# A change to a kernel

A Trainium2 kernel in raw Bass. Each change is traced through the code before it is run; then its result is given, and at the end why.

## The inputs

From the reference program:

~~~python
kernel_name = 'mk_rec_standalone_d1_rec_r8_857b22'
~~~

The reference program's inputs, by name, type and shape:

~~~text
r_x: int32 [1024, 100]
L0_rec_W1: float32 [256, 5000]
L0_rec_b1: float32 [256]
L0_rec_W2: float32 [625, 256]
L0_rec_b2: float32 [625]
~~~

## The kernel

This version passes the check below.

~~~python
import concourse.bass as bass
import concourse.mybir as mybir
from contextlib import ExitStack
BATCH, IDS, N_IDS, D, CLASSES = 1024, 100, 5000, 256, 625
P = 128
LO = 128
LO_BITS = 7
HI = -(-N_IDS // LO)
TILE = 128
TILES = BATCH // TILE
BANK = 512
D_HALVES = D // P
CUT = min(CLASSES, BANK)
BANKS_OF_CLASSES = ((0, CUT), (CUT, CLASSES))
COUNT_SLOTS = 3
STEPS = [(burst + lo, burst + hi) for burst in range(0, TILE, 32) for lo, hi in ((0, 11), (11, 22), (22, 32))]
COUNT_STEPS = len(STEPS)
BURSTS = COUNT_STEPS // COUNT_SLOTS
FIRST_BLOCKS = [(0, 32), (32, 64), (64, 96), (96, 128)]
BLOCKS = [(0, 64), (64, 96), (96, 128)]
CHUNKS = 10
CHUNK_HI = HI // CHUNKS
WHOLE_CHUNKS = [9]
HI_BEFORE = [20, 27, 31, 35]
WARM_UP = 14
KEEP_WARM = 8
assert len(HI_BEFORE) == BURSTS and TILES % 2 == 0
assert CHUNK_HI * CHUNKS == HI and 11 * HI <= BANK
def blocks_of(t):
    return FIRST_BLOCKS if t == 0 else BLOCKS
def blocks_until(t, row):
    earlier = sum(len(blocks_of(u)) for u in range(t))
    return earlier + 1 + [lo <= row < hi for lo, hi in blocks_of(t)].index(True)
def recommender(nc, ids, w1, b1, w2, b2, out):
    f32, f32r, bf16, i32 = mybir.dt.float32, mybir.dt.float32r, mybir.dt.bfloat16, mybir.dt.int32
    ALU, ACT = mybir.AluOpType, mybir.ActivationFunctionType
    with ExitStack() as ctx:
        def sb(name, shape, dt):
            return ctx.enter_context(nc.sbuf_tensor(name, shape, dt))
        def sem(name):
            return ctx.enter_context(nc.semaphore(name))
        ids_i = sb("ids_i", [IDS, BATCH], i32)
        lows_i = sb("lows_i", [IDS, BATCH], i32)
        lows = sb("lows", [IDS, BATCH, 2], bf16)
        highs = sb("highs", [IDS, BATCH, 2], bf16)
        digit = sb("digit", [P, LO], bf16)
        hot = sb("hot", [IDS, TILE, LO + HI], bf16)
        bits = sb("bits", [P, 2, HI, TILE], f32r)
        with nc.sbuf_tensor("w1_place", [P, HI, 2, D], f32) as w1_place:
            w1_s = w1_place[:, :, 1, :]
        w_parts = sb("w_parts", [P, HI, 2, D], f32r)
        w2_s = sb("w2_s", [P, D_HALVES, CLASSES], f32)
        b1_s = sb("b1_s", [P, D_HALVES], f32)
        b2_s = sb("b2_s", [P, CLASSES], f32)
        ident = sb("ident", [P, P], f32)
        h_high = sb("h_high", [TILE, D], f32)
        h = sb("h", [TILE, D], f32)
        hT = sb("hT", [P, 2, D_HALVES, TILE], f32)
        y = sb("y", [TILE, 2, CLASSES], f32)
        counts = ctx.enter_context(nc.psum_tensor("counts", [P, COUNT_SLOTS, BANK], f32))
        digit_bank = ctx.enter_context(nc.psum_tensor("digit_bank", [P, BANK], f32))
        digit_psum = digit_bank[:, 0:LO // 2].bitcast(bf16)
        wrap_psum = digit_bank[0:IDS, TILE:2 * TILE]
        id_psum = digit_bank[0:IDS, 2 * TILE:3 * TILE].bitcast(i32)
        low_psum = digit_bank[0:IDS, 3 * TILE:4 * TILE].bitcast(i32)
        acc = ctx.enter_context(nc.psum_tensor("acc", [TILE, 2 * BANK], f32))
        fin = ctx.enter_context(nc.psum_tensor("fin", [P, 2 * BANK], f32))
        fin_last = counts[:, 0:2].rearrange("p x n -> p (x n)")
        hT_psum = [acc[:, half * BANK:half * BANK + D].rearrange("p (c b) -> p c b", c=D_HALVES)
                   for half in range(2)]
        ids_landed = [sem(f"ids_landed{n}") for n in range(2)]
        small_landed = sem("small_landed")
        w_landed = [sem(f"w_landed{c}") for c in range(CHUNKS)]
        const_made = sem("const_made")
        vec_chain = sem("vec_chain")
        digit_in_psum = sem("digit_in_psum")
        digits_int = sem("digits_int")
        lows_first = sem("lows_first")
        highs_first = sem("highs_first")
        digits_ready = sem("digits_ready")
        w_high_ready = sem("w_high_ready")
        w_low_ready = sem("w_low_ready")
        w1_used = sem("w1_used")
        hot_ready = sem("hot_ready")
        counted = sem("counted")
        bits_ready = sem("bits_ready")
        acc_ready = sem("acc_ready")
        h_high_ready = sem("h_high_ready")
        h_ready = sem("h_ready")
        hT_in_psum = sem("hT_in_psum")
        hT_ready = sem("hT_ready")
        fin_ready = sem("fin_ready")
        y_ready = sem("y_ready")
        y_stored = [sem(f"y_stored{half}") for half in range(2)]
        pieces = [(0, TILE), (TILE, BATCH)]
        def rows_of(t):
            return slice(t * TILE, (t + 1) * TILE)
        def chunk(c):
            return slice(c * CHUNK_HI, (c + 1) * CHUNK_HI)
        def widen(copy, to, ints, t):
            return copy(to[:, rows_of(t), :], ints.unsqueeze(2).broadcast_to([IDS, TILE, 2]))
        block = ctx.enter_context(nc.Block())
        @block.sync
        def _(sp):
            for c in range(CHUNKS):
                if c in (0, 4):
                    lo, hi = pieces[c // 4]
                    sp.dma_start(ids_i[:, lo:hi], ids[:, lo:hi]).then_inc(ids_landed[c // 4], 16)
                sp.dma_start(w1_s[:, chunk(c), :], w1[:, chunk(c), :]).then_inc(w_landed[c], 16)
            sp.dma_start(w2_s[:, :, :], w2).then_inc(small_landed, 16)
            sp.dma_start(b1_s[:, :], b1).then_inc(small_landed, 16)
            sp.dma_start(b2_s[:, :], b2.broadcast_to([P, CLASSES])).then_inc(small_landed, 16)
            def store(t, lo=0, hi=CLASSES):
                sp.dma_start(out[rows_of(t), lo:hi], y[:, t % 2, lo:hi]).then_inc(y_stored[t % 2], 16)
            for t in range(TILES - 1):
                sp.wait_ge(y_ready, t + 1)
                store(t)
            sp.wait_ge(y_ready, TILES)
            store(TILES - 1, 0, CUT)
            sp.wait_ge(y_ready, TILES + 1)
            store(TILES - 1, CUT, CLASSES)
            sp.wait_ge(y_stored[0], 16 * (TILES // 2))
            sp.wait_ge(y_stored[1], 16 * (TILES // 2 + 1))
        @block.gpsimd
        def _(pool):
            nc.gpsimd.iota(digit[:, :], pattern=[[1, LO]], base=0, channel_multiplier=0,
                           allow_small_or_imprecise_dtypes=True).then_inc(const_made, 1)
            nc.gpsimd.memset(ident[:, :], 0.0).then_inc(const_made, 1)
            pool.wait_ge(const_made, 2)
            nc.gpsimd.affine_select(out=ident[:, :], in_=ident[:, :], compare_op=ALU.not_equal, fill=1.0,
                                    base=0, pattern=[[-1, P]], channel_multiplier=1).then_inc(const_made, 1)
            def split_low(c):
                pool.wait_ge(w_high_ready, c + 1)
                if c in WHOLE_CHUNKS:
                    pool.wait_ge(w1_used, WHOLE_CHUNKS.index(c) + 1)
                nc.gpsimd.tensor_tensor(w_parts[:, chunk(c), 1, :], w1_s[:, chunk(c), :],
                                        w_parts[:, chunk(c), 0, :].bitcast(f32), ALU.subtract)\
                    .then_inc(w_low_ready, 1)
            pool.wait_ge(lows_first, 1)
            for c in range(CHUNKS):
                split_low(c)
        @block.vector
        def _(dve):
            def cut(t, wrap, x_new, low, high):
                x = ids_i[:, rows_of(t)]
                if t > 0:
                    dve.wait_ge(digits_int, t)
                nc.vector.tensor_scalar(wrap, x, 0.0, float(N_IDS + 1), ALU.is_lt, ALU.mult).then_inc(vec_chain, 1)
                dve.wait_ge(vec_chain, 3 * t + 1)
                nc.vector.tensor_tensor(x_new, x, wrap, ALU.add).then_inc(vec_chain, 1)
                dve.wait_ge(vec_chain, 3 * t + 2)
                nc.vector.tensor_scalar(low, x_new, LO - 1, None, ALU.bitwise_and).then_inc(vec_chain, 1)
                nc.vector.tensor_scalar(high, x_new, LO_BITS, None, ALU.arith_shift_right).then_inc(digits_int, 1)
            def cut_past_gpsimd(t):
                cut(t, wrap_psum, id_psum, lows_i[:, rows_of(t)], ids_i[:, rows_of(t)])
            def one_hot(t, n):
                lo, hi = blocks_of(t)[n]
                if t > 0:
                    if n == 0 and t > 2:
                        dve.wait_ge(digits_ready, t - 2)
                    dve.wait_ge(counted, (t - 1) * COUNT_STEPS + hi // 32 * COUNT_SLOTS)
                rows = slice(t * TILE + lo, t * TILE + hi)
                for digits, at, width in ((lows, 0, LO), (highs, LO, HI)):
                    if t == 0 and n == 0 and digits is highs:
                        dve.wait_ge(highs_first, 1)
                    last = nc.vector.tensor_tensor(
                        hot[:, lo:hi, at:at + width].rearrange("m b (v w) -> m b v w", w=2),
                        digits[:, rows, :].unsqueeze(2).broadcast_to([IDS, hi - lo, width // 2, 2]),
                        digit_psum[0:IDS, 0:width].rearrange("m (v w) -> m v w", w=2).unsqueeze(1)
                        .broadcast_to([IDS, hi - lo, width // 2, 2]), ALU.is_equal)
                last.then_inc(hot_ready, 1)
            def add_halves(t):
                half = t % 2
                dve.wait_ge(h_high_ready, t + 1)
                if t > 0:
                    dve.wait_ge(hT_in_psum, t)
                nc.vector.tensor_tensor(h[:, :], acc[:, half * BANK + D:half * BANK + 2 * D], h_high[:, :], ALU.add)\
                    .then_inc(h_ready, 1)
            def finish(t):
                dve.wait_ge(fin_ready, t + 1)
                if t >= 2:
                    dve.wait_ge(y_stored[t % 2], (t // 2) * 16)
                nc.vector.tensor_tensor(y[:, t % 2, :], fin[:, 0:CLASSES], b2_s[:, :], ALU.add)\
                    .then_inc(y_ready, 1)
            dve.wait_ge(const_made, 1)
            nc.vector.tensor_copy(digit_bank[:, 0:LO // 2].bitcast(i32), digit[:, :].bitcast(i32))\
                .then_inc(digit_in_psum, 1)
            dve.wait_ge(ids_landed[0], 16)
            first_low, first_high = lows_i[:, rows_of(0)], ids_i[:, rows_of(0)]
            cut(0, first_low.bitcast(f32), first_high, first_low, first_high)
            dve.wait_ge(digit_in_psum, 1)
            dve.wait_ge(vec_chain, 3)
            widen(nc.vector.tensor_copy, lows, first_low, 0).then_inc(lows_first, 1)
            dve.wait_ge(lows_first, 1)
            for n in range(len(FIRST_BLOCKS)):
                one_hot(0, n)
            dve.wait_ge(ids_landed[1], 16)
            for t in range(1, 3):
                cut(t, wrap_psum, id_psum, low_psum, id_psum)
                dve.wait_ge(vec_chain, 3 * t + 3)
                widen(nc.vector.tensor_copy, lows, low_psum, t).then_inc(lows_first, 1)
                dve.wait_ge(digits_int, t + 1)
                widen(nc.vector.tensor_copy, highs, id_psum, t).then_inc(highs_first, 1)
                dve.wait_ge(lows_first, t + 1)
                dve.wait_ge(highs_first, t + 1)
                if t == 1:
                    for n in range(len(BLOCKS)):
                        one_hot(1, n)
            dve.wait_ge(small_landed, 3 * 16)
            for t in range(TILES - 1):
                if t + 2 < TILES:
                    one_hot(t + 2, 0)
                add_halves(t)
                if t + 3 < TILES:
                    cut_past_gpsimd(t + 3)
                if t + 2 < TILES:
                    one_hot(t + 2, 1)
                    one_hot(t + 2, 2)
                    finish(t)
            add_halves(TILES - 1)
            finish(TILES - 2)
            dve.wait_ge(y_stored[1], (TILES // 2 - 1) * 16)
            for part, (lo, hi) in enumerate(BANKS_OF_CLASSES):
                dve.wait_ge(fin_ready, TILES + part)
                nc.vector.tensor_tensor(y[:, 1, lo:hi], fin_last[:, lo:hi], b2_s[:, lo:hi], ALU.add)\
                    .then_inc(y_ready, 1)
        @block.scalar
        def _(act):
            def widen_tile(t):
                act.wait_ge(digits_int, t + 1)
                copy = lambda to, ints: nc.scalar.activation(to, ints, ACT.Copy)
                if t > 0:
                    widen(copy, lows, lows_i[:, rows_of(t)], t)
                widen(copy, highs, ids_i[:, rows_of(t)], t).then_inc(highs_first if t == 0 else digits_ready, 1)
            def split_high(c):
                act.wait_ge(w_landed[c], 16)
                nc.scalar.activation(w_parts[:, chunk(c), 0, :], w1_s[:, chunk(c), :], ACT.Copy)\
                    .then_inc(w_high_ready, 1)
            def to_bits(t, step):
                lo, hi = STEPS[step]
                act.wait_ge(counted, t * COUNT_STEPS + step + 1)
                if step == 0 and t >= 2:
                    act.wait_ge(acc_ready, t - 1)
                nc.scalar.activation(
                    bits[:, t % 2, :, lo:hi],
                    counts[:, step % COUNT_SLOTS, 0:(hi - lo) * HI].rearrange("p (b k) -> p k b", k=HI),
                    ACT.Sign).then_inc(bits_ready, 1)
            def take_high(t):
                act.wait_ge(acc_ready, t + 1)
                if t > 0:
                    act.wait_ge(h_ready, t)
                nc.scalar.activation(h_high[:, :], acc[:, t % 2 * BANK:t % 2 * BANK + D], ACT.Copy)\
                    .then_inc(h_high_ready, 1)
            def take_hT(t):
                act.wait_ge(hT_in_psum, t + 1)
                for c in range(D_HALVES):
                    last = nc.scalar.activation(hT[:, t % 2, c, :], hT_psum[t % 2][:, c, :], ACT.Identity,
                                                bias=b1_s[:, c:c + 1])
                last.then_inc(hT_ready, 1)
            def burst_to_bits(t, burst):
                for step in range(burst * COUNT_SLOTS, (burst + 1) * COUNT_SLOTS):
                    to_bits(t, step)
            widen_tile(0)
            split_high(0)
            burst_to_bits(0, 0)
            split_high(1)
            split_high(2)
            burst_to_bits(0, 1)
            split_high(3)
            burst_to_bits(0, 2)
            split_high(4)
            burst_to_bits(0, 3)
            for c in range(5, CHUNKS):
                split_high(c)
            for burst in range(BURSTS):
                burst_to_bits(1, burst)
            act.wait_ge(small_landed, 3 * 16)
            for t in range(TILES):
                take_high(t)
                for burst in range(BURSTS):
                    if t + 2 < TILES:
                        burst_to_bits(t + 2, burst)
                    if burst == 0:
                        take_hT(t)
                    if burst == 1 and t + 3 < TILES:
                        widen_tile(t + 3)
        @block.tensor
        def _(pe):
            def count(t, burst):
                pe.wait_ge(hot_ready, blocks_until(t, burst * 32 + 31))
                for step in range(burst * COUNT_SLOTS, (burst + 1) * COUNT_SLOTS):
                    if t * COUNT_STEPS + step >= COUNT_SLOTS:
                        pe.wait_ge(bits_ready, t * COUNT_STEPS + step - COUNT_SLOTS + 1)
                    lo, hi = STEPS[step]
                    for r in range(lo, hi):
                        last = nc.tensor.matmul(counts[:, step % COUNT_SLOTS, (r - lo) * HI:(r - lo + 1) * HI],
                                                hot[:, r, 0:LO], hot[:, r, LO:LO + HI], start=True, stop=True)
                    last.then_inc(counted, 1)
            def keep_warm(times):
                for _ in range(times):
                    nc.tensor.matmul(fin[:, 0:P], ident[:, :], ident[:, :], start=True, stop=True)
            def first_layer(t, lo, hi):
                half = t % 2
                if lo == 0:
                    pe.wait_ge(bits_ready, (t + 1) * COUNT_STEPS)
                    if t >= 2:
                        pe.wait_ge(h_ready, t - 1)
                for k in range(lo, hi):
                    if t == 1 and k % CHUNK_HI == 0:
                        pe.wait_ge(w_low_ready, k // CHUNK_HI + 1)
                    last = nc.tensor.matmul(acc[:, half * BANK:(half + 1) * BANK], bits[:, half, k, :],
                                            w_parts[:, k].rearrange("p x d -> p (x d)"),
                                            start=(k == 0), stop=(k == HI - 1))
                if hi == HI:
                    last.then_inc(acc_ready, 1)
            def first_tile(c, last_one=False):
                for k in range(c * CHUNK_HI, (c + 1) * CHUNK_HI):
                    if c in WHOLE_CHUNKS:
                        if k % CHUNK_HI == 0:
                            pe.wait_ge(w_landed[c], 16)
                        last = nc.tensor.matmul(acc[:, 0:D], bits[:, 0, k, :].bitcast(f32), w1_s[:, k, :],
                                                start=False, stop=False)
                    else:
                        if k % CHUNK_HI == 0:
                            pe.wait_ge(w_low_ready, c + 1)
                        last = nc.tensor.matmul(acc[:, 0:BANK], bits[:, 0, k, :],
                                                w_parts[:, k].rearrange("p x d -> p (x d)"), start=(k == 0),
                                                stop=(last_one and (k + 1) % CHUNK_HI == 0))
                if c in WHOLE_CHUNKS:
                    last.then_inc(w1_used, 1)
                elif last_one:
                    last.then_inc(acc_ready, 1)
            def transpose_h(t):
                pe.wait_ge(h_ready, t + 1)
                for c in range(D_HALVES):
                    last = nc.tensor.transpose(hT_psum[t % 2][:, c, :], h[:, c * P:(c + 1) * P], ident[:, :])
                last.then_inc(hT_in_psum, 1)
            def products(to, t, part, c):
                lo, hi = BANKS_OF_CLASSES[part]
                return nc.tensor.matmul(to[:, lo:hi], hT[:, t % 2, c, :], w2_s[:, c, lo:hi],
                                        start=(c == 0), stop=(c == D_HALVES - 1))
            def second_layer(t):
                pe.wait_ge(hT_ready, t + 1)
                if t > 0:
                    pe.wait_ge(y_ready, t)
                for part in range(2):
                    for c in range(D_HALVES):
                        last = products(fin, t, part, c)
                last.then_inc(fin_ready, 1)
            pe.wait_ge(const_made, 3)
            keep_warm(WARM_UP)
            for burst in range(BURSTS):
                count(0, burst)
                if burst < BURSTS - 1:
                    keep_warm(KEEP_WARM)
            pe.wait_ge(bits_ready, COUNT_STEPS)
            for c in range(6):
                first_tile(c)
            count(1, 0)
            first_tile(9)
            count(1, 1)
            first_tile(6)
            count(1, 2)
            first_tile(7)
            count(1, 3)
            first_tile(8, last_one=True)
            pe.wait_ge(small_landed, 3 * 16)
            for t in range(TILES - 2):
                done = 0
                for n, before in enumerate(HI_BEFORE):
                    first_layer(t + 1, done, before)
                    done = before
                    if n == 1:
                        second_layer(t)
                    count(t + 2, n)
                    if n == 0:
                        transpose_h(t)
                first_layer(t + 1, done, HI)
            t = TILES - 2
            first_layer(t + 1, 0, HI_BEFORE[1])
            transpose_h(t)
            first_layer(t + 1, HI_BEFORE[1], HI)
            pe.wait_ge(hT_ready, TILES - 1)
            pe.wait_ge(y_ready, TILES - 2)
            products(fin, t, 1, 0)
            products(fin, t, 1, 1)
            products(fin, t, 0, 0)
            transpose_h(TILES - 1)
            products(fin, t, 0, 1).then_inc(fin_ready, 1)
            pe.wait_ge(hT_ready, TILES)
            for part in range(2):
                products(fin_last, TILES - 1, part, 0)
                products(fin_last, TILES - 1, part, 1).then_inc(fin_ready, 1)
def kernel(r_x, L0_rec_W1, L0_rec_b1, L0_rec_W2, L0_rec_b2):
    import numpy as np
    import concourse.bacc as bacc
    from concourse.bass_utils import run_bass_kernel_spmd
    w1 = np.zeros((HI * LO, D), np.float32)
    w1[:N_IDS] = np.asarray(L0_rec_W1).T
    arrays = {
        "ids": np.ascontiguousarray(np.asarray(r_x).T),
        "w1": np.ascontiguousarray(w1.reshape(HI, LO, D).transpose(1, 0, 2)),
        "b1": np.ascontiguousarray(np.asarray(L0_rec_b1).reshape(D_HALVES, P).T),
        "w2": np.ascontiguousarray(np.asarray(L0_rec_W2).T.reshape(D_HALVES, P, CLASSES).transpose(1, 0, 2)),
        "b2": np.ascontiguousarray(np.asarray(L0_rec_b2).reshape(1, CLASSES)),
    }
    nc = bacc.Bacc("TRN2", target_bir_lowering=False, num_devices=1)
    drams = [nc.dram_tensor(name, a.shape, mybir.dt.from_np(a.dtype), kind="ExternalInput").ap()
             for name, a in arrays.items()]
    out = nc.dram_tensor("out", (BATCH, CLASSES), mybir.dt.float32, kind="ExternalOutput").ap()
    recommender(nc, *drams, out)
    return run_bass_kernel_spmd(nc, [arrays], core_ids=[0]).results[0]["out"]
~~~

## The check

Each version is built for the chip and then run in the instruction-level simulator with its race detector on. The run must end, and the outputs must be finite and agree with the reference within bounds. A version can fail by a data race, a semaphore race, a deadlock, NaN or inf, wrong values, a read of memory that it has not written, or a refusal by the build. The simulator fills memory that was never written with NaN and refuses most reads of bytes that still belong to an earlier tile.

## Change 1, to the kernel above

~~~diff
--- before.py
+++ after.py
@@ -12,6 +12,7 @@
 D_HALVES = D // P
 CUT = min(CLASSES, BANK)
 BANKS_OF_CLASSES = ((0, CUT), (CUT, CLASSES))
+LAST_PIECES = ((CUT, CLASSES), (0, CUT // 2), (CUT // 2, CUT))
 COUNT_SLOTS = 3
 STEPS = [(burst + lo, burst + hi) for burst in range(0, TILE, 32) for lo, hi in ((0, 11), (11, 22), (22, 32))]
 COUNT_STEPS = len(STEPS)
@@ -65,7 +66,6 @@
         low_psum = digit_bank[0:IDS, 3 * TILE:4 * TILE].bitcast(i32)
         acc = ctx.enter_context(nc.psum_tensor("acc", [TILE, 2 * BANK], f32))
         fin = ctx.enter_context(nc.psum_tensor("fin", [P, 2 * BANK], f32))
-        fin_last = counts[:, 0:2].rearrange("p x n -> p (x n)")
         hT_psum = [acc[:, half * BANK:half * BANK + D].rearrange("p (c b) -> p c b", c=D_HALVES)
                    for half in range(2)]
         ids_landed = [sem(f"ids_landed{n}") for n in range(2)]
@@ -88,6 +88,7 @@
         h_high_ready = sem("h_high_ready")
         h_ready = sem("h_ready")
         hT_in_psum = sem("hT_in_psum")
+        hT_half_ready = sem("hT_half_ready")
         hT_ready = sem("hT_ready")
         fin_ready = sem("fin_ready")
         y_ready = sem("y_ready")
@@ -115,12 +116,11 @@
             for t in range(TILES - 1):
                 sp.wait_ge(y_ready, t + 1)
                 store(t)
-            sp.wait_ge(y_ready, TILES)
-            store(TILES - 1, 0, CUT)
-            sp.wait_ge(y_ready, TILES + 1)
-            store(TILES - 1, CUT, CLASSES)
+            for n in (0, 2):
+                sp.wait_ge(y_ready, TILES + n)
+                store(TILES - 1, *LAST_PIECES[n])
             sp.wait_ge(y_stored[0], 16 * (TILES // 2))
-            sp.wait_ge(y_stored[1], 16 * (TILES // 2 + 1))
+            sp.wait_ge(y_stored[1], 16 * (TILES // 2 + 2))
         @block.gpsimd
         def _(pool):
             nc.gpsimd.iota(digit[:, :], pattern=[[1, LO]], base=0, channel_multiplier=0,
@@ -220,9 +220,9 @@
             add_halves(TILES - 1)
             finish(TILES - 2)
             dve.wait_ge(y_stored[1], (TILES // 2 - 1) * 16)
-            for part, (lo, hi) in enumerate(BANKS_OF_CLASSES):
-                dve.wait_ge(fin_ready, TILES + part)
-                nc.vector.tensor_tensor(y[:, 1, lo:hi], fin_last[:, lo:hi], b2_s[:, lo:hi], ALU.add)\
+            for n, (lo, hi) in enumerate(LAST_PIECES):
+                dve.wait_ge(fin_ready, TILES + n)
+                nc.vector.tensor_tensor(y[:, 1, lo:hi], counts[:, n, 0:hi - lo], b2_s[:, lo:hi], ALU.add)\
                     .then_inc(y_ready, 1)
         @block.scalar
         def _(act):
@@ -256,6 +256,8 @@
                 for c in range(D_HALVES):
                     last = nc.scalar.activation(hT[:, t % 2, c, :], hT_psum[t % 2][:, c, :], ACT.Identity,
                                                 bias=b1_s[:, c:c + 1])
+                    if t == TILES - 1 and c == 0:
+                        last.then_inc(hT_half_ready, 1)
                 last.then_inc(hT_ready, 1)
             def burst_to_bits(t, burst):
                 for step in range(burst * COUNT_SLOTS, (burst + 1) * COUNT_SLOTS):
@@ -284,6 +286,9 @@
                         take_hT(t)
                     if burst == 1 and t + 3 < TILES:
                         widen_tile(t + 3)
+            lo, hi = LAST_PIECES[1]
+            act.wait_ge(y_ready, TILES + 1)
+            nc.scalar.dma_start(out[rows_of(TILES - 1), lo:hi], y[:, 1, lo:hi]).then_inc(y_stored[1], 16)
         @block.tensor
         def _(pe):
             def count(t, burst):
@@ -335,9 +340,13 @@
                 for c in range(D_HALVES):
                     last = nc.tensor.transpose(hT_psum[t % 2][:, c, :], h[:, c * P:(c + 1) * P], ident[:, :])
                 last.then_inc(hT_in_psum, 1)
-            def products(to, t, part, c):
+            def products(t, part, c):
                 lo, hi = BANKS_OF_CLASSES[part]
-                return nc.tensor.matmul(to[:, lo:hi], hT[:, t % 2, c, :], w2_s[:, c, lo:hi],
+                return nc.tensor.matmul(fin[:, lo:hi], hT[:, t % 2, c, :], w2_s[:, c, lo:hi],
+                                        start=(c == 0), stop=(c == D_HALVES - 1))
+            def last_products(n, c):
+                lo, hi = LAST_PIECES[n]
+                return nc.tensor.matmul(counts[:, n, 0:hi - lo], hT[:, 1, c, :], w2_s[:, c, lo:hi],
                                         start=(c == 0), stop=(c == D_HALVES - 1))
             def second_layer(t):
                 pe.wait_ge(hT_ready, t + 1)
@@ -345,7 +354,7 @@
                     pe.wait_ge(y_ready, t)
                 for part in range(2):
                     for c in range(D_HALVES):
-                        last = products(fin, t, part, c)
+                        last = products(t, part, c)
                 last.then_inc(fin_ready, 1)
             pe.wait_ge(const_made, 3)
             keep_warm(WARM_UP)
@@ -382,15 +391,17 @@
             first_layer(t + 1, HI_BEFORE[1], HI)
             pe.wait_ge(hT_ready, TILES - 1)
             pe.wait_ge(y_ready, TILES - 2)
-            products(fin, t, 1, 0)
-            products(fin, t, 1, 1)
-            products(fin, t, 0, 0)
+            products(t, 1, 0)
+            products(t, 1, 1)
+            products(t, 0, 0)
             transpose_h(TILES - 1)
-            products(fin, t, 0, 1).then_inc(fin_ready, 1)
+            products(t, 0, 1).then_inc(fin_ready, 1)
+            pe.wait_ge(hT_half_ready, 1)
+            for n in range(len(LAST_PIECES)):
+                last_products(n, 0)
             pe.wait_ge(hT_ready, TILES)
-            for part in range(2):
-                products(fin_last, TILES - 1, part, 0)
-                products(fin_last, TILES - 1, part, 1).then_inc(fin_ready, 1)
+            for n in range(len(LAST_PIECES)):
+                last_products(n, 1).then_inc(fin_ready, 1)
 def kernel(r_x, L0_rec_W1, L0_rec_b1, L0_rec_W2, L0_rec_b2):
     import numpy as np
     import concourse.bacc as bacc
~~~

### Trace

1. Hunks in order.
- Constants: `LAST_PIECES = ((512, 625), (0, 256), (256, 512))`.
- `fin_last`, a view over counts banks 0 and 1, is removed.
- A new semaphore `hT_half_ready` is added.
- SP: the last tile's two stores now wait for `y_ready` 8 and 10. The closing wait on `y_stored[1]` goes from 16*5 = 80 to 16*6 = 96.
- DVE: the last loop has three pieces and reads `counts[:, n, 0:hi - lo]`, after `fin_ready` 8, 9, 10.
- ACT: `take_hT` increments `hT_half_ready` at t = 7, c = 0. At its end ACT waits for `y_ready` 9 and starts a DMA of piece 1 on its own queue.
- PE: `products` loses its `to` argument. `last_products(n, c)` writes counts bank n. The tail runs all c = 0 products after `hT_half_ready`, then all c = 1 products after `hT_ready`.

2. Names and pieces. Does any use of `fin_last` or the old signature survive? The DVE loop and the PE tail were its users, and both are rewritten. `second_layer` calls `products(t, part, c)`, and the tail calls `products(t, 1, 0)`, `(t, 1, 1)`, `(t, 0, 0)` and `(t, 0, 1)`. All have three arguments. The pieces cover 113 + 256 + 256 = 625 columns, without overlap. In ACT's body, `lo, hi` are locals of `_`; `to_bits` assigns its own pair, so nothing is captured wrongly.

3. The SP stores. `y_ready` gets 7 increments from `finish(0)` to `finish(6)`, then 8, 9, 10 from pieces 0, 1, 2, all from DVE. SP waits for 8 and stores columns 512:625, then for 10 and stores 256:512. ACT waits for 9 and stores 0:256. Each wait names the increment of the instruction that wrote the stored bytes. The DRAM ranges are disjoint and cover the row.

4. `y_stored[1]` totals. Tiles 1, 3, 5 give 48, and tile 7 gives three DMAs of 16, so 96 = 16 * (4 + 2). The last wait needs every increment, so it does not matter that two queues now raise the same semaphore, or which DMA finishes first. The Trainium skill's page on DMA warns that partial completions of two DMAs in flight can fill a count; is there a lower wait that this meets? DVE's `dve.wait_ge(y_stored[1], 48)` precedes the writes to `y[:, 1]`, and the tile 7 stores start only after `y_ready` 8, which DVE raises after that wait. So only tiles 1, 3, 5 can supply those 48. The earlier waits, 16 in `finish(3)` and 32 in `finish(5)`, likewise precede the next odd store.

5. Overwriting `y[:, 1]`. Its previous reader is the store of tile 5, the third DMA on `y_stored[1]`. The wait for 48 stands before the new loop, unchanged. Pieces 1 and 2 are written while SP's DMA of piece 0 reads columns 512:625; their columns are 0:512, so there is no shared byte.

6. PSUM banks of the last products. Piece 0 uses bank 0, 113 floats; pieces 1 and 2 use banks 1 and 2, 256 floats each. All lie within 512. Bank 2 is new as a destination for the last layer. Who touched it last? Tile 7's step 11 put its counts there (slot 11 % 3 = 2, 10 * 40 = 400 columns), and ACT's `to_bits(7, 11)` reads them, raising `bits_ready` to 96. Before `first_layer(7, 0, 27)`, PE waits `bits_ready, (t + 1) * COUNT_STEPS` = 8 * 12 = 96. That is on PE's own queue before any `last_products`, so all three banks are drained of ACT reads.

7. Accumulation. Three groups are open together: n = 0, 1, 2 with start at c = 0, then stop at c = 1. The skill's PSUM page says that a starting matmul clears the written bits over its whole 2 KiB bank and the quadrants it writes. Here each group has its own bank, so no start clears another group's bits. With shared banks, pieces 1 and 2 would have collided; `counts[:, n, ...]` separates them. The c = 1 matmul finds its own bits set and adds. `products(t, 0, 0)` and `(t, 0, 1)` write fin, a different tensor.

8. DVE reading while PE writes. `fin_ready`: `second_layer(0..5)` gives 6, `products(6, 0, 1)` gives 7, the pieces give 8, 9, 10. DVE waits 8 and reads bank 0 while PE may be writing c = 1 into bank 1 or 2. Bank 0 gets no further write, as both its products precede that increment. The same holds at 9 for bank 1 and at 10 for bank 2. Each DVE instruction has one PSUM input and one SBUF input (`b2_s`), and writes SBUF, which is legal.

9. `hT_half_ready`. ACT writes `hT[:, 1, 0, :]` at t = 7 and that instruction raises the semaphore once; PE waits for 1. The c = 0 products read only `hT[:, 1, 0, :]`, whose address is `t % 2` = 1. ACT meanwhile writes `hT[:, 1, 1, :]`, other bytes. The c = 1 products follow `pe.wait_ge(hT_ready, TILES)`, and `hT_ready` is raised by the c = 1 activation because `last` is reassigned in the loop; the two increments sit on different instructions. Could ACT overwrite `hT[:, 1]` under tile 5's products? Tile 7's `take_hT` waits `hT_in_psum` 8, raised by `transpose_h(7)`, which PE issues after tile 5's `second_layer`; PE's matmuls complete in program order per the tensor engine page.

10. ACT reads acc bank 1 for the c = 1 copy while PE already writes counts banks 0 to 2. These are different banks, and PE writes acc no more after `transpose_h(7)`.

11. Progress. PE at `hT_half_ready` needs ACT's `take_hT(7)`, which needs `transpose_h(7)`, already issued above. ACT's last wait, `y_ready` 9, comes after the whole tile loop, so it holds back no `take_hT`; DVE's piece 1 needs `fin_ready` 9 and the stored tile 5. There is no cycle. SP's wait for 96 also covers ACT's DMA before the end.

12. Operands. The products are float32 times float32 into float32, as the old tail had, with fewer columns. ACT is an engine that may issue a plain DMA; there is no cast. `w2_s` and `b1_s` are guarded by `small_landed` 48 on PE and ACT, `b2_s` likewise on DVE.

13. Weighing. No fault was found. The riskiest new access is PE's early write of counts bank 2 and the early read of half of hT; `pe.wait_ge(bits_ready, (t + 1) * COUNT_STEPS)` at 96 and `pe.wait_ge(hT_half_ready, 1)` close them. The version is expected to pass.

Verdict before the run: it passes the check (chance of passing: 95 in 100).

### Result

The version passed the check. It also gave the right result on a Trainium2 chip.

## Why change 1 passed

A near version failed with a data race:

~~~text
PsumBankConflict: PSUM bank conflict (core 0): DVE READ(counts) and the earlier PE WRITE(counts) both use PSUM bank 0, partitions 0-31, and nothing orders them: the earlier instruction is PE instruction #1431 and engine DVE is only synchronized with PE instructions through #1430.
Prior Instruction I-2224 :  PE Matmult out=[dt.float32@counts_set+256:[[1536, 128], [1, 256]]] in=[dt.float32@w2_s_set+881:[[1250, 128], [1, 256]], dt.float32@hT_set+384:[[512, 128], [1, 128]]] start_tensor_calc=False stop_tensor_calc=True tile_size=(128, 128) tile_position=(0, 0)  update:S[fin_ready]++1
[cut]
~~~

From that version to this one (the hunks that bear on the fault; one other is left out):

~~~diff
--- before.py
+++ after.py
@@ -67,5 +67,4 @@
         acc = ctx.enter_context(nc.psum_tensor("acc", [TILE, 2 * BANK], f32))
         fin = ctx.enter_context(nc.psum_tensor("fin", [P, 2 * BANK], f32))
-        fin_last = counts[:, 0:2].rearrange("p x n -> p (x n)")
         hT_psum = [acc[:, half * BANK:half * BANK + D].rearrange("p (c b) -> p c b", c=D_HALVES)
                    for half in range(2)]
@@ -224,5 +223,5 @@
             for n, (lo, hi) in enumerate(LAST_PIECES):
                 dve.wait_ge(fin_ready, TILES + n)
-                nc.vector.tensor_tensor(y[:, 1, lo:hi], fin_last[:, lo:hi], b2_s[:, lo:hi], ALU.add)\
+                nc.vector.tensor_tensor(y[:, 1, lo:hi], counts[:, n, 0:hi - lo], b2_s[:, lo:hi], ALU.add)\
                     .then_inc(y_ready, 1)
         @block.scalar
@@ -342,9 +341,12 @@
                     last = nc.tensor.transpose(hT_psum[t % 2][:, c, :], h[:, c * P:(c + 1) * P], ident[:, :])
                 last.then_inc(hT_in_psum, 1)
-            def products(to, t, part, c):
-                return products_of(to, t, *BANKS_OF_CLASSES[part], c)
-            def products_of(to, t, lo, hi, c):
-                return nc.tensor.matmul(to[:, lo:hi], hT[:, t % 2, c, :], w2_s[:, c, lo:hi],
-                                        start=(c == 0), stop=(c == D_HALVES - 1 and hi in (CUT, CLASSES)))
+            def products(t, part, c):
+                lo, hi = BANKS_OF_CLASSES[part]
+                return nc.tensor.matmul(fin[:, lo:hi], hT[:, t % 2, c, :], w2_s[:, c, lo:hi],
+                                        start=(c == 0), stop=(c == D_HALVES - 1))
+            def last_products(n, c):
+                lo, hi = LAST_PIECES[n]
+                return nc.tensor.matmul(counts[:, n, 0:hi - lo], hT[:, 1, c, :], w2_s[:, c, lo:hi],
+                                        start=(c == 0), stop=(c == D_HALVES - 1))
             def second_layer(t):
                 pe.wait_ge(hT_ready, t + 1)
@@ -390,15 +392,15 @@
             pe.wait_ge(hT_ready, TILES - 1)
             pe.wait_ge(y_ready, TILES - 2)
-            products(fin, t, 1, 0)
-            products(fin, t, 1, 1)
-            products(fin, t, 0, 0)
+            products(t, 1, 0)
+            products(t, 1, 1)
+            products(t, 0, 0)
             transpose_h(TILES - 1)
-            products(fin, t, 0, 1).then_inc(fin_ready, 1)
+            products(t, 0, 1).then_inc(fin_ready, 1)
             pe.wait_ge(hT_half_ready, 1)
-            products(fin_last, TILES - 1, 1, 0)
-            products(fin_last, TILES - 1, 0, 0)
+            for n in range(len(LAST_PIECES)):
+                last_products(n, 0)
             pe.wait_ge(hT_ready, TILES)
-            for lo, hi in LAST_PIECES:
-                products_of(fin_last, TILES - 1, lo, hi, 1).then_inc(fin_ready, 1)
+            for n in range(len(LAST_PIECES)):
+                last_products(n, 1).then_inc(fin_ready, 1)
 def kernel(r_x, L0_rec_W1, L0_rec_b1, L0_rec_W2, L0_rec_b2):
     import numpy as np
~~~

The place most easily broken is the tail, where DVE evacuates one piece while PE still computes the next. Piece n is read at `dve.wait_ge(fin_ready, TILES + n)`, which orders DVE only behind the matmul that raised that count. It is safe only if PE writes nothing later into that bank without waiting for the read. `counts[:, n, 0:hi - lo]`, used by both `last_products` and the DVE add, gives pieces 0, 1 and 2 the banks 0, 1 and 2.

The near version used `fin_last`, a view over two banks, so pieces `(0, 256)` and `(256, 512)` both lay in bank 0. The message shows the pair: the PE matmul writes counts at offset 256, 256 columns, and carries `S[fin_ready]++1`, so it is the last piece's c = 1 product. DVE is synchronized only through #1430 and the write is #1431. The read is likely piece 1, columns 0:256; the message does not print its columns. The columns are disjoint, yet the bank is shared.

The deciding rule is in the message and on the Trainium skill's PSUM page: PSUM is guarded by bank and quadrant, not by address. The earlier kernel kept one piece per bank, and its increment followed both products there. No chip run of the near version is shown; the skill page's measurements predict a collision error there if the accesses overlap.

The trace in hindsight. Step 8 decided it: each bank gets no further write after the increment that DVE waits for. Step 13 named another access as riskiest, the early writes and reads, but step 8 had already closed the one the near version broke. False step: 12, "with fewer columns": piece 0 still has 113 columns, as the old second part had; only the 512 columns were cut into 256 and 256. The other numbers recount: 96 for `bits_ready`, 400 columns in slot 2, 48 and 96 for `y_stored[1]`, 7 `fin_ready` increments before the last tile. No step rests on left-out lines. The pass agrees with the doubts closed on `hT_half_ready` and on the ACT store.

To carry over. When a result in PSUM is split so that one engine drains a piece while PE still writes the next, check that the pieces lie in different banks (or at least different quadrants): disjoint columns of one bank are not enough.
